# A change to a kernel

A Trainium2 kernel in raw Bass. Each change is traced through the code before it is run; then its result is given, and at the end why.

## The inputs

The reference program's inputs, by name, type and shape:

~~~text
L0_attn_x: float32 [16, 512, 128]
L0_attn_W_in: float32 [128, 512]
L0_attn_W_xp: float32 [256, 129]
L0_attn_W_B: float32 [64, 256]
L0_attn_W_C: float32 [64, 256]
L0_attn_W_out: float32 [256, 128]
L0_attn_D: float32 [256]
L0_attn_A_log: float32 []
L0_ffn_Wg: float32 [8, 128]
L0_ffn_ln_scale: float32 [8, 128]
L0_ffn_ln_bias: float32 [8, 128]
L0_ffn_W1: float32 [8, 128, 32]
L0_ffn_b1: float32 [8, 32]
L0_ffn_W2: float32 [8, 32, 128]
L0_ffn_b2: float32 [8, 128]
L1_attn_Wq: float32 [1024, 128]
L1_attn_Wk: float32 [1024, 128]
L1_attn_Wv: float32 [128, 128]
L1_attn_Wdl: float32 [192, 128]
L1_attn_Wdt: float32 [16, 128]
L1_attn_Wout: float32 [128, 128]
L1_attn_A_log: float32 [16]
L1_attn_dt_bias: float32 [16]
L1_attn_Lp: float32 [16, 12]
L1_attn_ln_g: float32 [128]
L1_attn_ln_b: float32 [128]
L1_ffn_wf: float32 [128, 128]
L1_ffn_uf: float32 [128, 128]
L1_ffn_bf: float32 [128]
L1_ffn_wi: float32 [128, 128]
L1_ffn_ui: float32 [128, 128]
L1_ffn_bi: float32 [128]
L1_ffn_wc: float32 [128, 128]
L1_ffn_uc: float32 [128, 128]
L1_ffn_bc: float32 [128]
L1_ffn_wo: float32 [128, 128]
L1_ffn_uo: float32 [128, 128]
L1_ffn_bo: float32 [128]
L1_ffn_in_c: float32 [128]
~~~

## The kernel

This version passes the check below. Parts that the changes do not touch are left out, as marked.

~~~python
import numpy as np
B, T, D = 16, 512, 128
TILES = T // 128
INNER, STATE = 256, 64
E, HID = 8, 32
H, HS, HD = 16, 64, 8
LEVELS = 10
CHUNK = 32
NODES = 32
EPS = 1e-5
BIG = 1e30
def _weight_columns():
    return {
        "Win": 2 * INNER, "wdelta": 2, "Dskip": 2, "A0": 1, "WgT": 32, "W1": E * HID,
# ... lines 15 to 21 stand in the diff
        "ident": 128, "sel6": 128, "sel7": 128, "sel_last": 128, "left": 128, "right": NODES,
        "diag": CHUNK, "own_chunk": 4, "own_head": 4, "sum_heads": CHUNK,
        "alpha_mask": 4 * 64, "beta_mask": TILES * 5 * H, "rank": E, "expert": E * HID, "b2_part": 3,
    }
def _offsets(columns):
# ... lines 27 to 31 left out
def build(nc, x, weights, consts, out):
# ... lines 33 to 37 left out
    wat, wwidth = _offsets(_weight_columns())
    cat, cwidth = _offsets(_const_columns())
    with ExitStack() as ctx:
        def sb(name, cols, dt=fp32, rows=128):
            return ctx.enter_context(nc.sbuf_tensor(name, [rows, cols], dt))
# ... lines 43 to 46 left out
        kept = wat["WinT"][0]
        W = sb("W", kept)
        K = sb("K", cwidth)
        def w(name, a=0, b=None, rows=128):
            at, width = wat[name]
            t = W if at < kept else gx
            at -= 0 if at < kept else kept
            return t[0:rows, at + a:at + (width if b is None else b)]
        def k(name, a=0, b=None, rows=128):
            at, width = cat[name]
            return K[0:rows, at + a:at + (width if b is None else b)]
        def tile(t, n, width=128):
            return t[:, n * width:(n + 1) * width]
        ident = k("ident")
        MB = sb("MB", INNER)
        MC = sb("MC", INNER)
        Mdelta = sb("Mdelta", 128)
        Gh = sb("Gh", H * 128, fp32r)
        Gl = sb("Gl", H * 128, fp32r)
        GT = sb("GT", H * 128)
        bias_u = sb("bias_u", 2)
        neg_a0 = sb("neg_a0", 1)
        neg_a1 = sb("neg_a1", H)
        expert_b = sb("expert_b", E * HID, bf16, 32)
        b2_b = sb("b2_b", D, bf16, 32)
# ... lines 72 to 112 left out
        beta = sb("beta", TILES * 5 * H)
        gx = sb("gx", H * T)
        pair = sb("pair", TILES * 512)
# ... lines 116 to 125 left out
        cgC, dts = ym[0:16, 0:T], pair[:, 0:10 * 64]
# ... lines 127 to 131 left out
        WQ, WK = w("Wq"), w("Wk")
        FIRST = 6
        end_hx = [tile(t, n, T) for t in (y, gelu, xi) for n in range(2)] + [tile(gx, n, T) for n in range(B - FIRST)]
        end_res = [tile(th, 0, T), tile(th, 1, T), xnT[:, :], xhT[:, :], xn[:, :], xh[:, :]] \
            + [tile(gx, n, T) for n in range(B - FIRST, H)] + [xin[:, :], tile(GT, 0, T), tile(GT, 1, T)] + [res[:, :]]
# ... lines 137 to 143 stand in the diff
            c0_ps c1_ps ch0_ready ch1_ready yd0_ready yd1_ready z0_ps z1_ps th0_ready th1_ready
            sz0_ready sz1_ready y0_ready y1_ready u0_ps u1_ps g0_ready g1_ready out0_ps x1_ready
            st1_ready mv1_ready ln1_ready r1_ready xn1_ready x1T_ps x1T_ready x1Th_ready x1Tl_ready vdw_ps vdw_ready hx_stored
            lam_steps lam_ready dt_in dt_act dt_steps g_ready gT_ps cgC_ready cgT_ps cgt_ready cgc_ps
            lev_diff lev_neg e4_ready alpha_steps beta_ready vp_ready r_ps r_copied m_ps m_copied
# ... lines 149 to 153 left out
        R = {n: sem(n) for n in names}
        def later(i, n=0):
            return not (isinstance(i, int) and i == 0 and n == 0)
# ... lines 157 to 166 left out
            stages(0, 1)
            with eng.Fori(1, B - 1) as i:
                stages(i, i + 1)
            stages(B - 1, None)
            after()
# ... lines 172 to 180 stand in the diff
                src = x[j:j + 1] if isinstance(j, int) else x[bass.ds(j, 1)]
                sp.dma_start(view(xin[:, :], "p (a k d) -> p a k d", a=1, d=D),
                             view(src, "a (k p) d -> p a k d", p=128)).then_inc(R["x_loaded"], 16)
            def row(dram, b):
                return view(dram[b:b + 1] if isinstance(b, int) else dram[bass.ds(b, 1)], "a p n -> p (a n)")
            def store_hx(i):
                sp.wait_ge(R["vdw_ready"], 4 * i + 4)
                sp.dma_start(view(row(hx_dram, i), "p (k d) -> p k d", d=D),
                             view(vdw[:, :], "p (k c) -> p k c", k=TILES)[:, :, 304:432]).then_inc(R["hx_stored"], 16)
            def store_res(i):
# ... lines 191 to 197 stand in the diff
                        store_res(i - 1)
                    store_hx(i)
            def after():
                def load(b):
                    half = R["end_loaded0" if b < FIRST else "end_loaded1"]
                    sp.dma_start(end_hx[b], row(hx_dram, b)).then_inc(half, 16)
                    if b < B - 1:
                        sp.dma_start(end_res[b], row(res_dram, b)).then_inc(half, 16)
                def store(b):
                    sp.wait_ge(R["end_add"], b + 1)
                    sp.dma_start(view(out[b], "(k p) d -> p k d", p=128),
                                 view(end_hx[b], "p (k d) -> p k d", d=D)).then_inc(R["end_stored"], 16)
                sp.wait_ge(R["res_stored"], 16 * (B - 1))
                sp.wait_ge(R["hx_stored"], 16 * B)
                sp.wait_ge(R["x1_ready"], B)
                sp.wait_ge(R["u1_ps"], B)
# ... lines 214 to 217 left out
                sp.wait_ge(R["s_ps"], 4 * B)
# ... lines 219 to 222 left out
                sp.wait_ge(R["end_stored"], 16 * B)
            schedule(sp, stages, before, after)
        @block.tensor
        def _(pe):
            def before():
                pe.wait_ge(R["loaded"], 48)
                for n, half in enumerate(("B", "C")):
                    rows = slice(64 * n, 64 * n + 64)
                    for q in range(2):
                        mm = pe.matmul(P0[n][:, 256 * q:256 * q + 256],
                                       w("WxpT", 128 * q, 128 * q + 128)[rows, :], w("WBC")[rows, :],
                                       start=True, stop=True)
                mm.then_inc(R["setup_ps"], 1)
                for e in range(E):
                    mm = pe.matmul(P1[0][32 * (e % 4):32 * (e % 4) + 32, e // 4:e // 4 + 1],
                                   w("W1", HID * e, HID * e + HID), w("lnb", e, e + 1), start=True, stop=True)
                mm.then_inc(R["setup_ps"], 1)
                for q in range(2):
                    mm = pe.matmul(P1[1][:, 0:128], w("WinT", 128 * q, 128 * q + 128),
                                   spread(w("wdelta", q, q + 1), [128, 128]), start=(q == 0), stop=(q == 1))
                mm.then_inc(R["setup_ps"], 1)
                pe.wait_ge(R["setup_ev"], 2)
                for n in range(2):
                    for q in range(2):
# ... lines 247 to 264 stand in the diff
                elif j == 1:
                    pe.wait_ge(R["g0_ready"], 1)
                pe.wait_ge(R["xn_ready"], j + 1)
                for n in range(TILES):
                    mm = pe.transpose(tile(P0[0], n), tile(xn, n), ident)
                mm.then_inc(R["xnT_ps"], 1)
                if not isinstance(j, int):
                    pe.wait_ge(R["ti_ready"], j - 1)
                elif j == 1:
                    pe.wait_ge(R["g1_ready"], 1)
                pe.wait_ge(R["xh_ready"], j + 1)
                for n in range(TILES):
                    mm = pe.transpose(tile(P0[1], n), tile(xh, n), ident)
                mm.then_inc(R["xhT_ps"], 1)
            def logits(j):
                if not isinstance(j, int):
                    pe.wait_ge(R["tg_ready"], j - 1)
                elif j == 1:
                    pe.wait_ge(R["x1_ready"], 1)
                pe.wait_ge(R["xnT_ready"], j + 1)
                pe.matmul(P0[2][0:32, :], w("WgT"), xnT[:, :], start=True, stop=True).then_inc(R["logit_ps"], 1)
                pe.matmul(P0[0][:, :], Mdelta[:, :], xnT[:, :], start=True, stop=True).then_inc(R["delta_ps"], 1)
            def project(j, bank, free, value, lhs, done):
                pe.wait_ge(R[free], value)
                pe.matmul(P0[bank][:, :], lhs, xnT[:, :], start=True, stop=True).then_inc(R[done], 1)
# ... lines 290 to 303 left out
            def gate_u(j, q):
# ... lines 305 to 309 left out
                pe.matmul(P0[q][:, :], expert_b[0:8, 128 * q:128 * q + 128], mask_b[0:8, :],
                          start=True, stop=False)
                pe.matmul(P0[q][:, :], w("W1", 128 * q, 128 * q + 128), xhT[:, :],
                          start=False, stop=True).then_inc(R[f"u{q}_ps"], 1)
            def out0(j):
# ... lines 315 to 317 left out
                for n in range(TILES):
                    o, t = tile(P0[2], n), slice(128 * n, 128 * n + 128)
                    pe.matmul(o, y[:, t], w("Wout0", 0, D), start=True, stop=False)
                    pe.matmul(o, y[:, 128 * n + T:128 * n + T + 128], w("Wout0", D), start=False, stop=False)
                    pe.matmul(o, gelu[:, t], w("W2", 0, D), start=False, stop=False)
                    pe.matmul(o, gelu[:, 128 * n + T:128 * n + T + 128], w("W2", D), start=False, stop=False)
                    mm = pe.matmul(o, oh_b[0:24, t], b2_b[0:24, :], start=False, stop=True)
                mm.then_inc(R["out0_ps"], 1)
# ... lines 326 to 331 stand in the diff
                mm.then_inc(R["x1T_ps"], 1)
# ... lines 333 to 338 stand in the diff
                        pe.wait_ge(R[free], 4 * j)
                    pe.matmul(P1[(2 + n) % 5][:, 0:VDW], tile(x1T, n), w("Wvdw"), start=True, stop=True)\
                        .then_inc(R["vdw_ps"], 1)
            def heads(i, a, b):
                for h in range(a, b):
                    if h < 4:
                        pe.wait_ge(R["vdw_ready"], 4 * i + h + 1)
                    else:
# ... lines 347 to 352 stand in the diff
            def gates_to_rows(i):
                if later(i):
                    pe.wait_ge(R["ob_ready"], i)
                pe.wait_ge(R["g_ready"], i + 1)
                for n in range(TILES):
                    mm = pe.transpose(P1[1][0:16, 128 * n:128 * n + 128],
                                      dts[:, 576 + 16 * n:576 + 16 * n + 16], ident)
                mm.then_inc(R["gT_ps"], 1)
            def sums_to_tokens(i):
                pe.wait_ge(R["loaded"], 48)
                pe.wait_ge(R["cgC_ready"], i + 1)
                for n in range(TILES):
                    mm = pe.transpose(P1[2][:, 16 * n:16 * n + 16], cgC[:, 128 * n:128 * n + 128], k("ident", 0, 16, 16))
                mm.then_inc(R["cgT_ps"], 1)
# ... lines 367 to 374 left out
            def left_halves(i):
                pe.wait_ge(R["vp_ready"], i + 1)
                for n in range(TILES):
# ... lines 378 to 381 left out
                    bank = P1[(3, 4, 0, 3)[n]]
                    if n == 1:
                        pe.matmul(bank[:, 384:512], tile(xn1, 0), vp[:, 512:640], start=True, stop=False)
                        pe.matmul(bank[:, 384:512], tile(xn1, 1), vp[:, 1024:1152], start=False, stop=True)
                    at = (0, 640, 1152, 1664)[n]
                    cols = 512 if n in (0, 2) else 384
                    pe.matmul(bank[:, 0:cols], tile(xn1, n), vp[:, at:at + cols], start=True, stop=True)\
# ... lines 389 to 394 stand in the diff
                    bank = P1[(4, 0, 3, 4)[g]]
                    for a in range(4):
                        h = 4 * g + a
                        mm = pe.matmul(bank[:, 120 * a:120 * a + 120], tile(GT, h),
                                       view(rs[:, 0:1920], "p (n c) -> p n c", c=128)[:, :, HD * h:HD * h + HD],
                                       start=True, stop=True)
                    mm.then_inc(R["m_ps"], 1)
            def pair_scores(i, n):
# ... lines 403 to 407 left out
                for c in range(4):
                    mm = pe.matmul(P1[1][32 * c:32 * c + 32, :], x1T[:, 128 * n + 32 * c:128 * n + 32 * c + 32],
                                   view(gx[:, :], "p (h t) -> p h t", h=H)[:, :, 128 * n + 32 * c:128 * n + 32 * c + 32],
                                   start=True, stop=True)
                mm.then_inc(R["s_ps"], 1)
# ... lines 413 to 419 left out
            def levels(i, n):
# ... lines 421 to 424 left out
                bank = P1[0]
                for c in range(2):
                    pe.matmul(bank[64 * c:64 * c + 64, 0:128], x1T[:, 128 * n + 64 * c:128 * n + 64 * c + 64],
                              node(4 * n + c), start=True, stop=True)
                full = [4 * n + 2] + [[], [3], [7], [11, 7]][n]
                for a, m in enumerate(full):
                    mm = pe.matmul(bank[:, 128 * (a + 1):128 * (a + 2)], tile(x1T, n), node(m), start=True, stop=True)
                mm.then_inc(R["lev_ps"], 1)
            def chunk_values(i, n):
# ... lines 434 to 438 left out
                for g in range(4):
                    at = 512 * n + 128 * g
                    mm = pe.matmul(tile(P1[3], g), pair[:, at:at + 128], vbd[:, at:at + 128], start=True, stop=True)
                mm.then_inc(R["y1_ps"], 1)
            def chunk_sums(i, n):
# ... lines 444 to 446 left out
                for c in range(4):
                    mm = pe.matmul(P1[4][32 * c:32 * c + 32, 0:128], k("sum_heads"),
                                   view(tile(ym, n % 2, 512), "p (g c v) -> p g c v", g=4, c=4)[:, :, c, :],
                                   start=True, stop=True)
                mm.then_inc(R["y2_ps"], 1)
            def turn_out(i):
                pe.wait_ge(R["w_ready"], 4 * i + 4)
                pe.wait_ge(R["yt_ready"], 4 * i + 4)
                for n in range(TILES):
                    mm = pe.transpose(tile(P1[1], n), tile(yt, n), ident)
                mm.then_inc(R["ytT_ps"], 1)
            def project_out(i):
                pe.wait_ge(R["ytT_ready"], i + 1)
                for n in range(TILES):
                    mm = pe.matmul(tile(P1[1], n), tile(ytT, n), w("WoutT"), start=True, stop=True)
                mm.then_inc(R["wo_ps"], 1)
            def recurrence(i, j, n):
# ... lines 464 to 468 left out
                pe.matmul(P0[n][:, :], w("gates_x", 128 * n, 128 * n + 128), x1T[:, :], start=True, stop=False)
                pe.matmul(P0[n][:, :], w("gates_c", 128 * n, 128 * n + 128), cell[:, :],
                          start=False, stop=True).then_inc(R[done], 1)
            def stages(i, j):
# ... lines 473 to 475 left out
                if i is not None:
                    heads(i, 0, 4)
                if j is not None:
                    turn_x(j)
                if i is not None:
                    heads(i, 4, 6)
                    gates_to_rows(i)
                    heads(i, 6, 7)
                    sums_to_tokens(i)
                    heads(i, 7, 8)
                if j is not None:
                    logits(j)
# ... lines 488 to 493 stand in the diff
                    cell_out()
                if i is not None:
                    heads(i, 12, 14)
                if j is not None:
# ... lines 498 to 503 stand in the diff
                    pair_scores(i, 0)
                    left_halves(i)
                    pair_levels(i, 0)
                    node_matrices(i)
# ... lines 508 to 549 left out
            def cell_out():
                pe.wait_ge(R["c_ready"], B)
                pe.wait_ge(R["tf_ready"], B)
                for n in range(TILES):
                    mm = pe.matmul(tile(P0[0], n), tile(cell, n), w("uo"), start=True, stop=True)
                mm.then_inc(R["cp_ps"], 1)
            schedule(pe, stages, before, lambda: None)
        @block.scalar
        def _(act):
            def logs():
                act.preload_act_table_set("natural_log_exp_and_others")
            def gelus():
# ... lines 562 to 567 stand in the diff
                act.wait_ge(R["setup_ps"], 1)
                for n in range(2):
                    cp = act.activation(tile(xi, n, 512), P0[n][:, :], ACT.Copy)
                cp.then_inc(R["setup_ev"], 1)
                act.wait_ge(R["setup_ps"], 3)
                act.activation(Mdelta[:, :], P1[1][:, 0:128], ACT.Copy).then_inc(R["setup_ev"], 1)
                act.wait_ge(R["setup_ps"], 4)
# ... lines 575 to 589 stand in the diff
                    .then_inc(R["ln0_steps"], 1)
                act.wait_ge(R["ln0_steps"], 2 * j + 1)
                act.activation(sm0[:, 4:8], sm0[:, 0:4], ACT.Exp, scale=-0.5).then_inc(R["r0_ready"], 1)
                act.wait_ge(R["vr_steps"], 2 * j + 2)
                act.activation(sm0[:, 16:20], sm0[:, 12:16], ACT.Ln, bias=EPS).then_inc(R["ln0_steps"], 1)
                act.wait_ge(R["ln0_steps"], 2 * j + 2)
                act.activation(sm0[:, 20:24], sm0[:, 16:20], ACT.Exp, scale=-0.5).then_inc(R["q0_ready"], 1)
            def turned(j):
# ... lines 598 to 600 left out
                act.activation(xnT[:, :], P0[0][:, :], ACT.Copy).then_inc(R["xnT_ready"], 1)
# ... lines 602 to 604 left out
                act.activation(xhT[:, :], P0[1][:, :], ACT.Copy).then_inc(R["xhT_ready"], 1)
            def delta(j):
# ... lines 607 to 609 left out
                act.activation(sp0[:, :], P0[0][:, :], ACT.Abs).then_inc(R["sp0_steps"], 1)
                act.wait_ge(R["sp0_steps"], 3 * j + 1)
                act.activation(sp0[:, :], sp0[:, :], ACT.Exp, scale=-1.0).then_inc(R["sp0_steps"], 1)
                act.wait_ge(R["sp0_steps"], 3 * j + 2)
                act.activation(sp0[:, :], sp0[:, :], ACT.Ln, bias=1.0).then_inc(R["sp0_steps"], 1)
            def decay(j):
                act.wait_ge(R["delta_ready"], j + 1)
                act.activation(decay0[:, :], decay0[:, :], ACT.Exp, scale=neg_a0[:, 0:1]).then_inc(R["decay0_ready"], 1)
            def xi_copy(j):
                if later(j):
                    act.wait_ge(R["yd1_ready"], j)
                for q, bank in ((0, 1), (1, 2)):
                    act.wait_ge(R[f"xi{q}_ps"], j + 1)
                    act.activation(tile(xi, q, T), P0[bank][:, :], ACT.Copy).then_inc(R[f"xi{q}_ready"], 1)
            def gates0(j):
                for q, bank in ((0, 1), (1, 2)):
# ... lines 626 to 628 left out
                    act.activation(tile(th, q, T), P0[bank][:, :], ACT.Tanh, scale=0.5).then_inc(R[f"th{q}_ready"], 1)
                if later(j):
                    act.wait_ge(R["out0_ps"], j)
                for q in range(2):
                    act.wait_ge(R[f"u{q}_ps"], j + 1)
                    act.activation(tile(gelu, q, T), P0[q][:, :], ACT.Gelu, bias=bias_u[:, q:q + 1])\
                        .then_inc(R[f"g{q}_ready"], 1)
            def rstd(i, mv, sm, ready, ln, done):
# ... lines 637 to 640 left out
                act.activation(sm[:, 4:8], sm[:, 0:4], ACT.Exp, scale=-0.5).then_inc(R[done], 1)
            def rstd2(i):
                rstd(i, mv2[:, :], sm2, "mv2_ready", "ln2_ready", "r2_ready")
            def turned1(i):
# ... lines 645 to 648 left out
                act.activation(x1T[:, :], P1[0][:, :], ACT.Copy).then_inc(R["x1T_ready"], 1)
                if later(i):
                    act.wait_ge(R["gx_ps"], 16 * i)
                act.activation(x1Th[:, :], P1[0][:, :], ACT.Copy).then_inc(R["x1Th_ready"], 1)
            def values(i):
# ... lines 654 to 659 left out
                for n in range(TILES):
                    act.wait_ge(R["vdw_ps"], 4 * i + n + 1)
                    act.activation(tile(vdw, n, VDW), P1[(2 + n) % 5][:, 0:VDW], ACT.Copy)\
                        .then_inc(R["vdw_ready"], 1)
            def heads(i, a, b):
                for h in range(a, b):
                    if h == 0:
                        if later(i):
                            act.wait_ge(R["s_ps"], 4 * i)
                    act.wait_ge(R["gx_ps"], 16 * i + h + 1)
                    act.activation(tile(gx, h, T), head_bank(h)[:, :], ACT.Copy).then_inc(R["gx_copied"], 1)
            def gate_logs(i):
# ... lines 672 to 674 left out
                act.activation(dts[:, 128:192], dts[:, 64:128], ACT.Exp, scale=-1.0).then_inc(R["dt_act"], 1)
                act.wait_ge(R["dt_act"], 3 * i + 2)
                act.activation(dts[:, 192:256], dts[:, 128:192], ACT.Ln, bias=1.0).then_inc(R["dt_act"], 1)
            def lam_logs(i):
# ... lines 679 to 689 left out
                act.activation(lam[:, :], lam[:, :], ACT.Exp, scale=-1.0).then_inc(R["lam_steps"], 1)
# ... lines 691 to 695 left out
            def pair_decay(i):
                act.wait_ge(R["diff_ready"], i + 1)
                act.activation(pair[:, :], pair[:, :], ACT.Abs).then_inc(R["diff_abs"], 1)
                act.wait_ge(R["diff_abs"], i + 1)
                act.activation(pair[:, :], pair[:, :], ACT.Exp, scale=-1.0).then_inc(R["decay_ready"], 1)
            def left_halves(i):
# ... lines 702 to 705 left out
                for n in range(TILES):
                    cols = 384 if n == 3 else 512
                    act.wait_ge(R["r_ps"], 4 * i + n + 1)
                    act.activation(rs[:, 512 * n:512 * n + cols], P1[(3, 4, 0, 3)[n]][:, 0:cols], ACT.Copy)\
                        .then_inc(R["r_copied"], 1)
            def node_matrices(i):
                act.wait_ge(R["nodesT_ready"], i + 1)
                for g in range(4):
                    act.wait_ge(R["m_ps"], 4 * i + g + 1)
                    src = view(P1[(4, 0, 3, 4)[g]][:, 0:480], "p (a n e) -> p a n e", a=4, e=HD)
                    dst = view(ms[:, 0:1920], "p (n g a e) -> p g a n e", g=4, a=4, e=HD)[:, g]
                    for a in range(4):
                        cp = act.activation(dst[:, a], src[:, a], ACT.Copy)
                    cp.then_inc(R["m_copied"], 1)
            def project_out(i):
                act.wait_ge(R["ytT_ps"], i + 1)
                act.activation(ytT[:, :], P1[1][:, :], ACT.Copy).then_inc(R["ytT_ready"], 1)
            def recurrence(i, n):
                ps, done = (("f_ps", "tf_ready"), ("i_ps", "ti_ready"), ("g_ps", "tg_ready"))[n]
                act.wait_ge(R[ps], i + 1)
                act.activation((tf, ti, tg)[n][:, :], P0[n][:, :], ACT.Tanh, bias=w("gate_b", n, n + 1),
                               scale=(0.5, 0.5, 1.0)[n]).then_inc(R[done], 1)
            def end_tanh(b):
# ... lines 729 to 735 stand in the diff
                    if j is None:
                        gate_logs(i)
                    heads(i, 0, 2)
                    if j is not None:
                        gate_logs(i)
                    heads(i, 2, 4)
                if j is not None:
                    turned(j)
                if i is not None:
                    heads(i, 4, 6)
# ... lines 746 to 751 left out
                if i is not None:
                    heads(i, 6, 8)
                if j is not None:
                    delta(j)
                if i is not None:
# ... lines 757 to 762 stand in the diff
                    heads(i, 12, 14)
                    if later(i):
# ... lines 765 to 770 stand in the diff
                    left_halves(i)
                    node_matrices(i)
                gelus()
                if j is not None:
                    gates0(j)
# ... lines 776 to 791 left out
                rstd2(B - 1)
                gelus()
                for b in range(FIRST, B):
                    end_tanh(b)
            schedule(act, stages, before, after)
# ... lines 797 to 802 stand in the diff
                def step(ins):
                    steps[0] += 1
                    ins.then_inc(R["folded"], 1)
                    dve.wait_ge(R["folded"], steps[0])
                part, rest = am[:, 0:128], am[:, 128:256]
                step(dve.memset(am[:, 256:384], 0.0))
                for n in range(3):
                    step(dve.tensor_copy(b2_b[:, :], b2 if n == 0 else rest))
                    step(dve.tensor_copy(part, b2_b[:, :]))
                    step(dve.tensor_tensor(rest, b2 if n == 0 else rest, part, ALU.subtract))
# ... lines 813 to 815 left out
                step(dve.tensor_copy(expert_b[:, :], k("expert", rows=32)))
                step(dve.memset(oh[:, :], 0.0))
                step(dve.memset(ones[:, :], 1.0))
                dve.wait_ge(R["setup_ps"], 2)
# ... lines 820 to 822 left out
                dl = w("Wvdw", 128, 288)
                step(dve.tensor_tensor(dl, dl, w("Lp"), ALU.mult))
                step(dve.tensor_scalar(w("Wout0"), w("Wout0"), 0.5, None, ALU.mult))
                step(dve.tensor_scalar(w("gates_c"), w("gates_c"), 0.5, None, ALU.mult))
                step(dve.tensor_scalar(w("gate_b", 0, 2), w("gate_b", 0, 2), 0.5, None, ALU.mult))
# ... lines 828 to 841 stand in the diff
                last.then_inc(R[mv_ready], 1)
            def normalise(dst, src, mv, r):
                for n in range(TILES):
                    last = dve.tensor_scalar(tile(dst, n), tile(src, n), mv[:, 2 * n:2 * n + 1], r[:, n:n + 1],
                                             ALU.subtract, ALU.mult)
                return last
            def norm0(j):
                dve.wait_ge(R["x_loaded"], 16 * (j + 1))
                stats(xin, st0, mv0, "st0_ready", "mv0_ready", j)
                dve.wait_ge(R["r0_ready"], j + 1)
                var, r = view(mv0[:, :], "p (k s) -> p k s", s=2)[:, :, 1], sm0[:, 4:8]
                dve.tensor_tensor(sm0[:, 8:12], var, r, ALU.mult).then_inc(R["vr_steps"], 1)
                if later(j):
                    dve.wait_ge(R["xnT_ps"], j)
                dve.wait_ge(R["vr_steps"], 2 * j + 1)
                dve.tensor_tensor(sm0[:, 12:16], sm0[:, 8:12], r, ALU.mult).then_inc(R["vr_steps"], 1)
                normalise(xn, xin, mv0, r).then_inc(R["xn_ready"], 1)
                dve.wait_ge(R["q0_ready"], j + 1)
                dve.tensor_tensor(sm0[:, 24:28], sm0[:, 20:24], r, ALU.mult).then_inc(R["rr_ready"], 1)
                if later(j):
                    dve.wait_ge(R["xhT_ps"], j)
                dve.wait_ge(R["rr_ready"], j + 1)
                normalise(xh, xin, mv0, sm0[:, 24:28]).then_inc(R["xh_ready"], 1)
            def turn_logits(j):
                dve.wait_ge(R["logit_ps"], j + 1)
                dve.transpose(lgT[:, :], P0[2][0:32, :]).then_inc(R["top1_steps"], 1)
            def top1(j):
# ... lines 869 to 877 left out
                dve.tensor_tensor(val, eq, spread(k("rank", rows=32).unsqueeze(1), [32, 16, E]), ALU.mult)\
# ... lines 879 to 882 left out
                rows = view(oh[:, :], "p (c r e) -> p c r e", c=16, e=E)
                for r in range(3):
                    last = dve.tensor_tensor(rows[:, :, r], val, spread(mx2.unsqueeze(2), [32, 16, E]), ALU.is_equal)
# ... lines 886 to 892 left out
                dve.tensor_scalar(mask_b[:, :], ohT[:, :], 1.0, BIG, ALU.subtract, ALU.mult)\
                    .then_inc(R["top1_steps"], 1)
            def delta(j):
# ... lines 896 to 898 left out
                dve.scalar_tensor_tensor(decay0[:, :], P0[0][:, :], 0.0, sp0[:, :], ALU.max, ALU.add)\
                    .then_inc(R["delta_ready"], 1)
            def scan_inputs(j):
                if later(j):
                    dve.wait_ge(R["out0_ps"], j)
                for q, bank in ((0, 0), (1, 1)):
                    dve.wait_ge(R[f"b{q}_ps"], j + 1)
                    dve.wait_ge(R[f"xi{q}_ready"], j + 1)
                    dve.tensor_tensor(tile(y, q, T), P0[bank][:, :], tile(xi, q, T), ALU.mult)\
                        .then_inc(R[f"bx{q}_ready"], 1)
            def scans(j):
# ... lines 910 to 914 left out
                for q, bank in ((0, 2), (1, 0)):
                    dve.wait_ge(R[f"c{q}_ps"], j + 1)
                    dve.wait_ge(R[f"h{q}_ready"], j + 1)
                    dve.tensor_tensor(tile(y, q, T), P0[bank][:, :], tile(y, q, T), ALU.mult)\
                        .then_inc(R[f"ch{q}_ready"], 1)
            def gate0(j, q):
                dve.wait_ge(R[f"th{q}_ready"], j + 1)
                dve.scalar_tensor_tensor(tile(th, q, T), tile(th, q, T), 1.0, P0[1 + q][:, :], ALU.add, ALU.mult)\
# ... lines 923 to 927 left out
            def sum0(j):
# ... lines 929 to 931 left out
                dve.tensor_tensor(x1[:, :], P0[2][:, :], xin[:, :], ALU.add).then_inc(R["x1_ready"], 1)
# ... lines 933 to 940 left out
            def gate_inputs(i):
                c = lambda n: dts[:, 64 * n:64 * n + 64]
                heads = lambda ap: view(ap, "p (k h) -> p k h", k=TILES)
# ... lines 944 to 946 left out
                dve.tensor_tensor(heads(c(0)), view(vdw[:, :], "p (k c) -> p k c", k=TILES)[:, :, 288:304],
                                  spread(w("dtb").unsqueeze(1), [128, TILES, H]), ALU.add).then_inc(R["dt_in"], 1)
            def gates1(i):
                c = lambda n: dts[:, 64 * n:64 * n + 64]
                heads = lambda ap: view(ap, "p (k h) -> p k h", k=TILES)
                dve.wait_ge(R["dt_act"], 3 * i + 2)
                dve.tensor_scalar(c(4), c(2), 1.0, 1.0, ALU.add, ALU.subtract).then_inc(R["dt_steps"], 1)
# ... lines 954 to 966 left out
                dve.tensor_tensor(heads(c(9)), heads(c(8)), spread(neg_a1[:, :].unsqueeze(1), [128, TILES, H]), ALU.mult)\
# ... lines 968 to 1002 left out
            def level_factors(i):
                dve.wait_ge(R["cgc_ps"], i + 1)
                P = P1[2]
                dve.tensor_tensor(view(lev[:, 0:128], "p (a m) -> p a m", a=2), view(P[:, 64:192], "p (a m) -> p a m", a=2),
                                  spread(cgt[:, :].unsqueeze(1), [128, 2, 64]), ALU.subtract)
                dve.tensor_tensor(view(lev[:, 128:192], "p (a b h) -> p a b h", a=2, b=2),
                                  spread(view(P[:, 192:224], "p (a h) -> p a h", a=2).unsqueeze(2), [128, 2, 2, H]),
                                  view(cgt[:, :], "p (a b h) -> p a b h", a=2, b=2), ALU.subtract)
                dve.tensor_tensor(view(lev[:, 192:256], "p (a h) -> p a h", a=TILES),
                                  spread(P[:, 224:240].unsqueeze(1), [128, TILES, H]),
                                  view(cgt[:, :], "p (a h) -> p a h", a=TILES), ALU.subtract).then_inc(R["lev_diff"], 1)
# ... lines 1014 to 1016 left out
            def level_weights(i):
# ... lines 1018 to 1029 left out
                dve.tensor_tensor(bt[:, :, 0:2], spread(e[:, :, 0:1], [128, TILES, 2, H]), bm[:, :, 0:2], ALU.mult)
                dve.tensor_tensor(bt[:, :, 2:5], e[:, :, 1:4], bm[:, :, 2:5], ALU.mult).then_inc(R["beta_ready"], 1)
            def token_rows(i):
# ... lines 1033 to 1035 left out
                dve.transpose(view(pair[:, :], "p (m t) -> p m t", t=CHUNK), spread(cgt[:, :].unsqueeze(2), [128, 64, CHUNK]))\
                    .then_inc(R["cgrow_ready"], 1)
            def pair_weights(i, n):
# ... lines 1039 to 1041 left out
                dve.tensor_tensor(tile(pair, n, 512), tile(pair, n, 512), P1[2][:, :], ALU.mult)\
# ... lines 1043 to 1046 left out
                dve.tensor_tensor(tile(pair, n, 512), tile(pair, n, 512), tile(self_lam, n, 512), ALU.add)\
# ... lines 1048 to 1050 left out
                dve.tensor_tensor(tile(pair, n, 512), tile(pair, n, 512), P1[1][:, :], ALU.mult)\
                    .then_inc(R["w_ready"], 1)
            def level_sum(i, n):
# ... lines 1054 to 1056 left out
                for at, level, count in runs:
                    o = view(lv[:, 128 * at:128 * (at + count)], "p (l h e) -> p l h e", l=count, e=HD)
                    p = view(P1[0][:, 128 * at:128 * (at + count)], "p (l h e) -> p l h e", l=count, e=HD)
                    last = dve.tensor_tensor(o, p, spread(al[:, level:level + count].unsqueeze(3), [128, count, H, HD]),
# ... lines 1061 to 1103 left out
            def cell_out():
                dve.wait_ge(R["cp_ps"], 1)
                dve.wait_ge(R["res_init"], B)
                dve.tensor_tensor(view(c_out[:, :], "p (k d) -> p k d", d=D), view(P0[0][:, :], "p (k d) -> p k d", d=D),
                                  spread(w("bo").unsqueeze(1), [128, TILES, D]), ALU.add).then_inc(R["cp_ready"], 1)
            def end_add(b):
                dve.wait_ge(R["end_tanh"], b + 1)
                if b == B - 1:
# ... lines 1112 to 1120 stand in the diff
                        attention_out(i - 1)
                    gate_inputs(i)
                    if later(i) and j is not None:
                        recurrence(i - 1)
                    gates1(i)
# ... lines 1126 to 1168 left out
                if j is not None:
                    gate0(j, 1)
                if i is not None:
                    own_heads(i, 2)
                    pair_weights(i, 3)
                    level_sum(i, 2)
                    tile_sum(i, 2)
                    level_sum(i, 3)
                if j is None:
                    for b in range(FIRST):
                        end_add(b)
                else:
                    sum0(j)
                    norm1(j)
                if i is not None:
                    own_heads(i, 3)
# ... lines 1185 to 1197 left out
        def _(pool):
            def residual(j):
# ... lines 1200 to 1202 left out
                pool.tensor_tensor(view(res[:, :], "p (k d) -> p k d", d=D), view(x1[:, :], "p (k d) -> p k d", d=D),
                                   spread(w("lnbias").unsqueeze(1), [128, TILES, D]), ALU.add).then_inc(R["res_init"], 1)
            def low_part(i):
                pool.wait_ge(R["loaded"], 48)
                pool.wait_ge(R["x1Th_ready"], i + 1)
                pool.tensor_tensor(x1Tl[:, :], x1T[:, :], x1Th[:, :], ALU.subtract).then_inc(R["x1Tl_ready"], 1)
# ... lines 1209 to 1235 left out
            def pair_differences(i):
                pool.wait_ge(R["loaded"], 48)
                pool.wait_ge(R["cgrow_ready"], i + 1)
                pw = view(pair[:, :], "p (m t) -> p m t", t=CHUNK)
                pool.tensor_tensor(pw, pw, spread(cgt[:, :].unsqueeze(2), [128, 64, CHUNK]), ALU.subtract)\
                    .then_inc(R["diff_ready"], 1)
            def level_values(i):
# ... lines 1243 to 1246 left out
                for n, runs in enumerate((((0, 5),), ((0, 3), (4, 1)), ((0, 4),), ((0, 3),))):
                    v = view(vdw[:, VDW * n:VDW * n + 128], "p (h e) -> p h e", e=HD)
                    bt = view(beta[:, 80 * n:80 * n + 80], "p (s h) -> p s h", h=H)
                    for slot, count in runs:
                        last = pool.tensor_tensor(view(vp[:, at:at + 128 * count], "p (s h e) -> p s h e", s=count, e=HD),
                                                  spread(v.unsqueeze(1), [128, count, H, HD]),
                                                  spread(bt[:, slot:slot + count].unsqueeze(3), [128, count, H, HD]),
# ... lines 1254 to 1256 left out
            def keep_skip(i):
                pool.wait_ge(R["loaded"], 48)
# ... lines 1259 to 1261 left out
            def finish(i):
                pool.wait_ge(R["n_ready"], i + 1)
                pool.tensor_tensor(view(skip[:, :], "p (k d) -> p k d", d=D), view(skip[:, :], "p (k d) -> p k d", d=D),
                                   spread(w("lng").unsqueeze(1), [128, TILES, D]), ALU.mult).then_inc(R["ng_ready"], 1)
# ... lines 1266 to 1293 left out
def _columns_of(a, rows=128):
    n = a.shape[0] // rows
    return a.reshape(n, rows, -1).transpose(1, 0, 2).reshape(rows, -1)
# ... lines 1297 to 1302 left out
def _consts():
# ... lines 1304 to 1310 left out
    for level in range(5, 0, -1):
        size = 1 << level
        for m in range(CHUNK // size):
            inside = (q // size == m)
            first = q % size < size // 2
            right[:, at] = inside & ~first
            for chunk in range(4):
                left[32 * chunk + at, :] = inside & first & (c == chunk)
            at += 1
    alpha = np.zeros((128, 4, TILES, H), np.float32)
# ... lines 1321 to 1324 left out
    beta = np.zeros((128, TILES, 5, H), np.float32)
# ... lines 1326 to 1345 left out
    return _pack(_const_columns(), parts)
def kernel(**inputs):
    import numpy as _np
    import concourse.bacc as _bacc
    from concourse import mybir as _mybir
# ... lines 1351 to 1356 stand in the diff
        "A0": rows(a["L0_attn_A_log"]), "WgT": a["L0_ffn_Wg"].T,
        "W1": a["L0_ffn_W1"].transpose(1, 0, 2).reshape(D, -1), "lns": a["L0_ffn_ln_scale"].T,
        "lnb": a["L0_ffn_ln_bias"].T, "b1": _columns_of(a["L0_ffn_b1"].reshape(-1, 1)),
        "Wout0": _columns_of(a["L0_attn_W_out"]), "W2": _columns_of(a["L0_ffn_W2"].reshape(E * HID, D)),
        "b2": _np.concatenate([a["L0_ffn_b2"]] * 3, 0),
        "WinT": _columns_of(a["L0_attn_W_in"][:, :INNER].T), "WxpT": w_xp[:, 1:].T,
        "WBC": _np.concatenate([a["L0_attn_W_B"], a["L0_attn_W_C"]], 0),
        "Wvdw": _np.concatenate([a["L1_attn_Wv"].T,
                                 a["L1_attn_Wdl"].reshape(H, 12, D)[:, :LEVELS].reshape(-1, D).T,
                                 a["L1_attn_Wdt"].T, a["L1_ffn_wo"].T], 1),
        "Lp": rows(a["L1_attn_Lp"][:, :LEVELS]), "dtb": rows(a["L1_attn_dt_bias"]), "A1": rows(a["L1_attn_A_log"]),
        "lng": rows(a["L1_attn_ln_g"]), "lnbias": rows(a["L1_attn_ln_b"]), "WoutT": a["L1_attn_Wout"].T,
        "gates_x": _np.concatenate([a["L1_ffn_wf"].T, a["L1_ffn_wi"].T, a["L1_ffn_wc"].T], 1),
# ... lines 1370 to 1376 stand in the diff
        "in_weights": _pack(_weight_columns(), parts),
        "in_consts": _consts(),
    }
    nc = _bacc.Bacc("TRN2", target_bir_lowering=False, num_devices=1)
    fp32 = _mybir.dt.float32
    args = [nc.dram_tensor(name, v.shape, fp32, kind="ExternalInput").ap() for name, v in arrays.items()]
    args.append(nc.dram_tensor("out_0", (B, T, D), fp32, kind="ExternalOutput").ap())
# ... lines 1384 to 1386 left out
~~~

## The check

Each version is built for the chip and then run in the instruction-level simulator with its race detector on. The run must end, and the outputs must be finite and agree with the reference within bounds. A version can fail by a data race, a semaphore race, a deadlock, NaN or inf, wrong values, a read of memory that it has not written, or a refusal by the build. The simulator fills memory that was never written with NaN and refuses most reads of bytes that still belong to an earlier tile. The race detector takes semaphore waits and drains, with what follows from them, as order. Queue order serves between TensorE's matmuls and transposes, except in the row-tile case below; on another engine it does not order a compute instruction's write after an earlier compute instruction's read, whatever the distance. It also counts as data races, when nothing orders them, two engines on one PSUM bank and 32-partition quadrant, reads included; two matmuls from different row tiles of one tiling mode into one bank and quadrant; and two Pool instructions in which different Q7 cores both read or both write the same 16 partitions, the cores being counted from each operand's start partition. A wait on an engine's compute instruction covers its earlier compute instructions. Most reads of SBUF or PSUM bytes last written under another tensor's name are refused, padding included.

## Change 1, to the kernel above

~~~diff
--- before.py
+++ after.py
@@ -15,7 +15,7 @@
         "lns": E, "lnb": E, "b1": 2, "Wout0": 2 * D, "W2": 2 * D, "b2": D,
         "Wvdw": 128 + 160 + 16 + 128, "dtb": H, "A1": H, "lng": D, "lnbias": D,
         "WoutT": D, "gates_x": 3 * D, "gates_c": 3 * D, "gate_b": 3, "uo": D, "bo": D, "c0": 1,
-        "WinT": 2 * D, "WxpT": INNER, "WBC": INNER, "Lp": 160, "Wq": H * D, "Wk": H * D,
+        "WinT": 2 * D, "WxpT": INNER, "WBC": INNER, "Lp": 160, "Wq": H * D // 2, "Wk": H * D // 2,
     }
 def _const_columns():
     return {
@@ -137,7 +137,7 @@
         c_out = x1
         P0 = [psum(f"p0_{n}") for n in range(3)]
         P1 = [psum(f"p1_{n}") for n in range(5)]
-        names = """loaded folded setup_ps setup_ev setup_done
+        names = """loaded heads_loaded folded setup_ps setup_ev setup_done G_ps G_ready Gh_ready Gl_ready
             x_loaded st0_ready mv0_ready ln0_steps r0_ready vr_steps q0_ready rr_ready xn_ready xh_ready
             xnT_ps xhT_ps xnT_ready xhT_ready logit_ps top1_steps ohT_ready delta_ps sp0_steps delta_ready decay0_ready
             xi0_ps xi1_ps xi0_ready xi1_ready b0_ps b1_ps bx0_ready bx1_ready h0_ready h1_ready
@@ -172,9 +172,12 @@
         @block.sync
         def _(sp):
             def before():
+                load_x(0)
+                first = wat["Wq"][0]
+                sp.dma_start(gx[:, 0:first - kept], weights[:, kept:first]).then_inc(R["loaded"], 16)
+                sp.dma_start(K[:, :], consts).then_inc(R["loaded"], 16)
                 sp.dma_start(W[:, :], weights[:, 0:kept]).then_inc(R["loaded"], 16)
-                sp.dma_start(gx[:, 0:wwidth - kept], weights[:, kept:wwidth]).then_inc(R["loaded"], 16)
-                sp.dma_start(K[:, :], consts).then_inc(R["loaded"], 16)
+                sp.dma_start(gx[:, first - kept:wwidth - kept], weights[:, first:wwidth]).then_inc(R["heads_loaded"], 16)
             def load_x(j):
                 if later(j):
                     sp.wait_ge(R["x1_ready"], j)
@@ -191,7 +194,7 @@
                 sp.wait_ge(R["res_ready"], i + 1)
                 sp.dma_start(row(res_dram, i), res[:, :]).then_inc(R["res_stored"], 16)
             def stages(i, j):
-                if j is not None:
+                if i is not None and j is not None:
                     load_x(j)
                 if i is not None:
                     if later(i):
@@ -247,18 +250,19 @@
                         mm = pe.matmul(P1[2][:, 256 * n:256 * n + 256], w("WinT", 128 * q, 128 * q + 128),
                                        tile(xi, n, 512)[:, 256 * q:256 * q + 256], start=(q == 0), stop=(q == 1))
                 mm.then_inc(R["setup_ps"], 1)
-                for g in range(4):
-                    for n, (lhs, rhs) in enumerate(((WQ, WK), (WK, WQ))):
-                        bank = (P1[3], P1[4])[n] if g % 2 == 0 else (P0[2], P0[1])[n]
-                        if g >= 2:
-                            pe.wait_ge(R["setup_ev"], 6 + 2 * (g - 2) + n + 1)
-                        for a in range(4):
-                            h = 4 * g + a
-                            rows, cols = slice(0, HS), slice(D * h, D * h + D)
-                            mm = pe.matmul(bank[:, 128 * a:128 * a + 128], lhs[rows, cols], rhs[rows, cols],
-                                           start=True, stop=True)
-                        mm.then_inc(R["setup_ps"], 1)
-                pe.wait_ge(R["setup_done"], 4)
+                pe.wait_ge(R["setup_done"], 3)
+            def fold_heads(a, b):
+                pe.wait_ge(R["heads_loaded"], 16)
+                for m in range(a, b):
+                    g, lhs, rhs = m // 2, (WQ, WK)[m % 2], (WK, WQ)[m % 2]
+                    if m >= 5:
+                        pe.wait_ge(R["G_ready"], m - 4)
+                    for a in range(4):
+                        h = 4 * g + a
+                        rows, cols = slice(HS * (h // 8), HS * (h // 8) + HS), slice(D * (h % 8), D * (h % 8) + D)
+                        mm = pe.matmul(P1[m % 5][:, 128 * a:128 * a + 128], lhs[rows, cols], rhs[rows, cols],
+                                       start=True, stop=True)
+                    mm.then_inc(R["G_ps"], 1)
             def turn_x(j):
                 if not isinstance(j, int):
                     pe.wait_ge(R["tf_ready"], j - 1)
@@ -326,6 +330,8 @@
             def turn_x1(j):
                 if later(j):
                     pe.wait_ge(R["lev_ready"], 4 * j)
+                else:
+                    pe.wait_ge(R["G_ready"], 8)
                 pe.wait_ge(R["xn1_ready"], j + 1)
                 for n in range(TILES):
                     mm = pe.transpose(tile(P1[0], n), tile(xn1, n), ident)
@@ -333,6 +339,8 @@
             def values(j):
                 pe.wait_ge(R["x1T_ready"], j + 1)
                 for n, free in enumerate(("dlam_ready", "ym_ready", "yt_ready", "x1Th_ready")):
+                    if n == 0 and not later(j):
+                        pe.wait_ge(R["G_ready"], 8)
                     if n == 3:
                         pe.wait_ge(R[free], j + 1)
                     elif later(j):
@@ -347,6 +355,8 @@
                         pe.wait_ge(R["gx_copied"], 16 * i + h - 2)
                     if h == 0:
                         pe.wait_ge(R["x1Tl_ready"], i + 1)
+                        if not later(i):
+                            pe.wait_ge(R["Gl_ready"], 1)
                     pe.matmul(head_bank(h)[:, :], tile(Gl, h), x1Th[:, :], start=True, stop=False)
                     pe.matmul(head_bank(h)[:, :], tile(Gh, h), x1Tl[:, :], start=False, stop=False)
                     pe.matmul(head_bank(h)[:, :], tile(Gh, h), x1Th[:, :], start=False, stop=True).then_inc(R["gx_ps"], 1)
@@ -389,6 +399,8 @@
                         .then_inc(R["r_ps"], 1)
             def node_matrices(i):
                 pe.wait_ge(R["r_copied"], 4 * i + 4)
+                if not later(i):
+                    pe.wait_ge(R["G_ready"], 8)
                 for g in range(4):
                     if g == 3:
                         pe.wait_ge(R["m_copied"], 4 * i + 1)
@@ -488,6 +500,8 @@
                 if i is not None:
                     left_ends(i)
                     heads(i, 8, 12)
+                else:
+                    fold_heads(0, 5)
                 if j is not None:
                     scan_x(j)
                 else:
@@ -498,6 +512,8 @@
                     scan_b(j)
                 if i is not None:
                     heads(i, 14, H)
+                else:
+                    fold_heads(5, 8)
                 if j is not None:
                     scan_c(j)
                 if i is not None:
@@ -562,6 +578,7 @@
                 act.preload_act_table_set("gelu_and_others")
             def before():
                 logs()
+                rstd0(0)
                 act.wait_ge(R["loaded"], 48)
                 act.activation(neg_a0[:, :], w("A0"), ACT.Exp).then_inc(R["setup_ev"], 1)
                 act.activation(neg_a1[:, :], w("A1"), ACT.Exp).then_inc(R["setup_done"], 1)
@@ -575,15 +592,16 @@
                 act.activation(MB[:, :], P1[2][:, 0:256], ACT.Copy).then_inc(R["setup_ev"], 1)
                 act.activation(MC[:, :], P1[2][:, 256:512], ACT.Copy).then_inc(R["setup_ev"], 1)
                 act.mul(w("uo"), w("uo"), 0.5).then_inc(R["setup_ev"], 1)
-                for g in range(4):
-                    for n, dst in enumerate((pair, GT)):
-                        bank = (P1[3], P1[4])[n] if g % 2 == 0 else (P0[2], P0[1])[n]
-                        act.wait_ge(R["setup_ps"], 5 + 2 * g + n)
-                        act.activation(tile(dst, g, 512), bank[:, :], ACT.Copy, scale=HS ** -0.5)\
-                            .then_inc(R["setup_ev"], 1)
-                act.wait_ge(R["setup_ev"], 14)
-                act.activation(Gh[:, :], pair[:, :], ACT.Copy).then_inc(R["setup_done"], 1)
+                act.wait_ge(R["setup_ev"], 6)
                 act.mul(neg_a0[:, :], neg_a0[:, :], -1.0).then_inc(R["setup_done"], 1)
+            def fold_heads(a, b):
+                for m in range(a, b):
+                    act.wait_ge(R["G_ps"], m + 1)
+                    act.activation(tile((pair, GT)[m % 2], m // 2, 512), P1[m % 5][:, :], ACT.Copy, scale=HS ** -0.5)\
+                        .then_inc(R["G_ready"], 1)
+                if b == 8:
+                    act.wait_ge(R["G_ready"], 8)
+                    act.activation(Gh[:, :], pair[:, :], ACT.Copy).then_inc(R["Gh_ready"], 1)
             def rstd0(j):
                 act.wait_ge(R["mv0_ready"], j + 1)
                 act.activation(sm0[:, 0:4], view(mv0[:, :], "p (k s) -> p k s", s=2)[:, :, 1], ACT.Ln, bias=EPS)\
@@ -729,7 +747,7 @@
                 act.wait_ge(R["end_sum"], b + 1)
                 act.activation(end_hx[b], end_hx[b], ACT.Tanh).then_inc(R["end_tanh"], 1)
             def stages(i, j):
-                if j is not None:
+                if i is not None and j is not None:
                     rstd0(j)
                 if i is not None:
                     values(i)
@@ -757,6 +775,8 @@
                     heads(i, 8, 10)
                     level_decay(i)
                     heads(i, 10, 12)
+                else:
+                    fold_heads(0, 5)
                 if j is not None:
                     xi_copy(j)
                 if i is not None:
@@ -765,6 +785,8 @@
                         rstd2(i - 1)
                 if j is not None:
                     decay(j)
+                if i is None:
+                    fold_heads(5, 8)
                 if i is not None:
                     heads(i, 14, H)
                     pair_decay(i)
@@ -797,6 +819,7 @@
         @block.vector
         def _(dve):
             def before():
+                norm0(0)
                 dve.wait_ge(R["loaded"], 48)
                 b2 = w("b2", rows=32)
                 steps = [0]
@@ -828,14 +851,17 @@
                 step(dve.tensor_scalar(cell[:, :], spread(w("c0"), [128, T]), 2.0, None, ALU.mult))
                 dve.wait_ge(R["setup_done"], 1)
                 step(dve.tensor_scalar(neg_a1[:, :], neg_a1[:, :], -1.0, None, ALU.mult))
+                dve.sem_inc(R["setup_done"], 1)
                 dve.wait_ge(R["setup_done"], 3)
-                dve.tensor_tensor(Gl[:, :], pair[:, :], Gh[:, :], ALU.subtract).then_inc(R["setup_done"], 1)
-                dve.wait_ge(R["setup_done"], 4)
+            def heads_low_part():
+                dve.wait_ge(R["Gh_ready"], 1)
+                dve.tensor_tensor(Gl[:, :], pair[:, :], Gh[:, :], ALU.subtract).then_inc(R["Gl_ready"], 1)
             def stats(src, st, mv, st_ready, mv_ready, i):
                 for n in range(TILES):
                     last = dve.bn_stats(st[:, 6 * n:6 * n + 6], tile(src, n))
                 last.then_inc(R[st_ready], 1)
-                dve.wait_ge(R["loaded"], 48)
+                if not isinstance(i, int):
+                    dve.wait_ge(R["loaded"], 48)
                 dve.wait_ge(R[st_ready], i + 1)
                 for n in range(TILES):
                     last = dve.bn_aggr(mv[:, 2 * n:2 * n + 2], st[:, 6 * n:6 * n + 6])
@@ -1112,9 +1138,9 @@
                     dve.wait_ge(R["res_ready"], B)
                 dve.tensor_tensor(end_hx[b], end_hx[b], end_res[b], ALU.add).then_inc(R["end_add"], 1)
             def stages(i, j):
-                if j is not None:
+                if i is not None and j is not None:
                     norm0(j)
-                else:
+                elif j is None:
                     recurrence(i - 1)
                 if i is not None:
                     if later(i):
@@ -1351,6 +1377,7 @@
     from concourse.bass_utils import run_bass_kernel_spmd as _run
     a = {n: _np.asarray(v) for n, v in inputs.items()}
     rows = lambda v, n=128: _np.repeat(v.reshape(1, -1), n, 0)
+    heads = lambda v: _np.concatenate([_columns_of(v[:H * HS // 2], HS), _columns_of(v[H * HS // 2:], HS)], 0)
     w_xp = a["L0_attn_W_xp"]
     parts = {
         "Win": a["L0_attn_W_in"], "wdelta": _columns_of(w_xp[:, 0:1]), "Dskip": _columns_of(a["L0_attn_D"][:, None]),
@@ -1370,7 +1397,7 @@
         "gates_c": _np.concatenate([a["L1_ffn_uf"].T, a["L1_ffn_ui"].T, a["L1_ffn_uc"].T], 1),
         "gate_b": _np.stack([a["L1_ffn_bf"], a["L1_ffn_bi"], a["L1_ffn_bc"]], 1),
         "uo": a["L1_ffn_uo"].T, "bo": rows(a["L1_ffn_bo"]), "c0": a["L1_ffn_in_c"][:, None],
-        "Wq": _columns_of(a["L1_attn_Wq"], HS), "Wk": _columns_of(a["L1_attn_Wk"], HS),
+        "Wq": heads(a["L1_attn_Wq"]), "Wk": heads(a["L1_attn_Wk"]),
     }
     arrays = {
         "in_x": _np.ascontiguousarray(a["L0_attn_x"]),
~~~

### Trace

1. Hunks in order.
- Columns: `Wq` and `Wk` halve to 1024 columns each, in the tail held in `gx`.
- Names: adds `heads_loaded`, `G_ps`, `G_ready`, `Gh_ready`, `Gl_ready`.
- sync `before`: `load_x(0)` moves first, three DMAs go on `loaded`, and the head weights go on `heads_loaded`. sync `stages` skips `load_x` when i is None.
- tensor: the `setup_ps` fold loop is removed and the final wait becomes `setup_done` 3. `fold_heads` runs over the five P1 banks, with new waits in `turn_x1`, `values`, `heads` and `node_matrices`. Calls are `fold_heads(0, 5)` and `fold_heads(5, 8)` in the i-None stage.
- scalar: `rstd0(0)` moves into `before`. `fold_heads` copies P1 to `pair` and `GT`, then writes `Gh`.
- vector: `norm0(0)` moves into `before`, and `sem_inc` on `setup_done` is added. The `Gl` subtract moves into `heads_low_part`, `stats` drops a wait for int i, and the `stages` condition changes.
- host: `heads` packs 16 heads over two 64-row halves.

2. Packing. `_columns_of(v[:512], 64)` gives 64 rows by 8*128 = 1024 columns, and two of these stack to 128 rows. Head h is read at rows `HS * (h // 8)` and columns `D * (h % 8)`. Head 0 is rows 0-63, columns 0-127. Head 7 ends at column 1024. Head 8 is rows 64-127, column 0. Head 15 is rows 64-127, columns 896-1023. This agrees with the host, and both operands start on the same partition. The inner `for a` shadows the argument only after `range(a, b)` has been evaluated.

3. Loads. `loaded` receives three increments of 16, and every printed wait on it is for 48, so only the full sum meets it. The fourth DMA has its own semaphore, and `fold_heads` waits `heads_loaded` for 16. The two `gx` ranges meet at `first - kept` without overlap. The first use of WinT, WxpT and WBC follows `loaded` 48.

4. Does the early `norm0(0)` hang? Vector waits `x_loaded` 16, which `load_x(0)` supplies with no wait because `later(0)` is false. It then signals `mv0_ready` and waits `r0_ready`. Scalar runs `rstd0(0)` right after `logs()`. Its second half waits `vr_steps` 2, which vector issues before waiting `q0_ready`. The exchange finishes without any weight. In the i-None stage all three engines skip their part, so counts stay at one per batch. At i = B-1, j None, vector still takes `recurrence(i - 1)` through the `elif`. Whether unseen setup scratch shares bytes with `xn` or `xh` is in left-out lines.

5. `setup_ev` and `setup_done`. Scalar raises `setup_ev` for neg_a0, xi, Mdelta, MB, MC and uo, which makes 6, and it waits for 6. `setup_done` gets one from the neg_a1 Exp, one from vector's `sem_inc`, and one from the neg_a0 multiply. Vector's wait for 1 is always met first by the Exp, since scalar's queue is FIFO and the multiply comes later. The waits for 3 need all three. `sem_inc` is a sequencer action, and the Trainium skill warns that such an increment does not signal completion of engine work. Here the preceding `step` has already waited on `folded`, so the neg_a1 multiply is complete. The tensor engine's wait for 3 covers MB, MC and Mdelta through scalar's last instruction.

6. Fold banks. m = 0..4 take P1[0..4] and m = 5, 6, 7 take P1[0], P1[1], P1[2]. Groups m = 0..3 use rows 0-63 and m = 4..7 use rows 64-127. Is there a row-tile clash in a bank? P1[0] sees m = 0, then m = 5 on the other row tile. The wait `G_ready` >= 1 puts scalar's copy of m = 0 between them. m = 6 waits 2 and m = 7 waits 3, so they are covered likewise. Within one m all four matmuls share a row tile. Earlier setup readers of P1[0], P1[1] and P1[2] are covered by `setup_done` 3. Afterwards `turn_x1` waits `G_ready` 8 before P1[0] is reused.

7. Fold progress. Tensor issues m = 0..4 with no scalar dependency beyond earlier stages. Scalar's `fold_heads(0, 5)` consumes them before `xi_copy`. Tensor's m = 5 waits `G_ready` 1, which scalar supplies before it needs anything from the second part. Scalar reaches `fold_heads(5, 8)` after `decay(0)`, and no printed line makes tensor's second part wait on that. `G_ready` reaches 8, and `Gh` is copied from `pair` with `Gh_ready` going to 1.

8. Who writes `Gl`? The old line sat in vector's `before` and ran. The new one is inside:
`def heads_low_part():` / `dve.wait_ge(R["Gh_ready"], 1)` / `dve.tensor_tensor(Gl[:, :], ...).then_inc(R["Gl_ready"], 1)`.
Where is it called? The vector hunks add only the definition. The `stages` hunk changes the condition around `norm0(j)` and turns `else` into `elif`, with no call.
Could an added call sit in left-out lines? Hunk numbers settle it. The hunk at 828 maps to 851 and grows from 14 to 17 lines, which leaves an offset of 26. The next goes from 1112 to 1138, offset 26. It keeps 9 lines, and the host hunk goes from 1351 to 1377, again 26. No other added lines exist, and unchanged lines come from a version in which this function did not exist. The function is therefore never called.

9. Consequence. Tensor `heads(0, 0, 4)` at h = 0 runs `pe.wait_ge(R["x1Tl_ready"], i + 1)`. Then, since `later(0)` is false, it runs `pe.wait_ge(R["Gl_ready"], 1)`. `Gl_ready` has no incrementer anywhere else in the diff, and its name is new in it. The wait stays at 0 for ever. Scalar then waits on `gx_ps` 1 in its `heads(0, 0, 2)`, and tensor's `turn_x(1)` never issues, so the vector and sync chains stop as well. The run cannot reach `end_stored`.

10. Does something certain come before it? `Gl` is read only behind the stuck wait, so its unwritten bytes are never read. `node_matrices` with its `G_ready` wait is also unreached. The added operands are SBUF or PSUM reads by scalar and tensor with fp32 outputs, the forms used by the removed code. No build refusal or ordering fault showed in steps 2 to 7.

11. Weighing. The fold, packing and early normalisation hold on the printed lines. An alias race in left-out allocations stays possible but has no printed support. The missing call is certain on every schedule, so the forecast is a hang at the first head product of batch 0, where tensor waits on `Gl_ready`.

Verdict before the run: it deadlocks (chance of passing: 3 in 100).

### Result

The version deadlocked.

~~~text
DeadlockException: Deadlock detected!
simulate(): machine quiescent with 45 timeline(s) still parked — deadlock:
  core 0 I-1339: parked on SemWait { wait: SyncWait { sync_type: semaphore, id: 194, ant_name: Some("gx_ps"), wait_mode: sem_ge_imm, wait_value: Some(1), wait_reg: None }, receive_overhead_ns: 8 }
  core 0 I-2036: parked on SemWait { wait: SyncWait { sync_type: semaphore, id: 176, ant_name: Some("dt_act"), wait_mode: sem_ge_imm, wait_value: Some(2), wait_reg: None }, receive_overhead_ns: 7 }
  core 0 I-2796: parked on SemWait { wait: SyncWait { sync_type: semaphore, id: 196, ant_name: Some("cgrow_ready"), wait_mode: sem_ge_imm, wait_value: Some(1), wait_reg: None }, receive_overhead_ns: 35 }
[cut]
~~~

## Trying a fix

Steps 8 and 9 found this fault. The printed part of the message, which is cut, shows `gx_ps` waited for 1 in scalar's `heads` and `dt_act` for 2 in vector's `gates1`; both sit behind tensor's wait on `Gl_ready`. A repair must call `heads_low_part` once, before batch 0's `norm1`.

~~~diff
--- before.py
+++ after.py
@@ -1195,4 +1195,6 @@
                 if j is not None:
                     gate0(j, 1)
+                if i is None:
+                    heads_low_part()
                 if i is not None:
                     own_heads(i, 2)
~~~

Scalar issues `fold_heads(5, 8)` before `gates0(0)`, so the new wait on `Gh_ready` adds no cycle after `gate0(j, 1)`. The read of `pair` precedes `norm1(0)`, so `xn1_ready` and then `x1T_ready`, `vdw_ps` and `vdw_ready` likely order it before `gate_inputs` rewrites `dts`. The call is made once, so `Gl_ready` reaches 1. What remains is a race or an alias in left-out lines, from the early `norm0(0)` or the fold, that the deadlock hid. Chance of passing: 77 in 100.

The patched version passed the check.

The run confirms that the added call ends the deadlock and that no hidden race or alias fails the check; the version was not run on a chip. The patch cures the fault and gives up no part of the change. "Must" before `norm1` is too strong: progress needs the call only ahead of `gates1(0)`'s wait on `dt_act`. Right values also need it ahead of `gate_inputs(0)`, which overwrites part of `pair` through `dts` while the subtract still needs it. The order through `vdw_ready` is a guess at left-out lines of `gate_inputs`, but the printed code gives the order another way: `norm0(1)` makes vector wait on its own `st0_ready`, a later instruction than the subtract, before `gate_inputs(0)` writes.

## Why change 1 failed

The rule comes from the code: a `wait_ge` for 1 on a semaphore that starts at 0 needs an increment that is issued, and a function that is defined but not called issues none. Before the change the subtract into `Gl` stood in the vector engine's `before`, which always ran, and tensor's wait for `setup_done` 4 covered it. A chip would hang too (not run), as the Trainium skill's hang guide counts unsatisfiable semaphore waits among the causes.

The trace in hindsight. The forecast was right. Step 8 decided it: the hunk offsets (23 plus 3 is 26, and 26 again at the next two headers) leave no room for a call of `heads_low_part` in left-out lines. Step 9 then followed the wait to scalar's `gx_ps` 1.

Step 10 is false in "with fp32 outputs": `Gh` and `Gl` are declared `fp32r`. Nothing hung on it, since the removed lines wrote the same tensors.

Step 4 left setup scratch against `xn` and `xh` to left-out lines, and step 11 kept an alias race open. The patched version keeps those moves and passes, which settles both for the checker only.

To carry over. When a change moves a setup instruction out of straight-line code into a new function with its own semaphore, find the call on that engine as well as the definition, and use the hunk offsets to test whether a call could lie in unprinted lines.
